# A change to a kernel

A Trainium2 kernel in raw Bass. Each change is traced through the code before it is run; then its result is given, and at the end why.

## The inputs

From the reference program:

~~~python
kernel_name = 'mk_flamingo_gated_d1_seqx_r2_16b317'
~~~

The reference program's inputs, by name, type and shape:

~~~text
x: float32 [16, 256, 1024]
ctx_1024: float32 [16, 256, 512]
mask_Bx1x2048_ff1: float32 [16, 1, 1024]
mask_Bx1x1024_ff1: float32 [16, 1, 512]
g_xattn: float32 [1]
g_ffn: float32 [1]
L0_xattn_wq: float32 [256, 256]
L0_xattn_bq: float32 [256]
L0_xattn_wk: float32 [256, 256]
L0_xattn_bk: float32 [256]
L0_xattn_wv: float32 [256, 256]
L0_xattn_bv: float32 [256]
L0_xattn_wo: float32 [256, 256]
L0_xattn_bo: float32 [256]
L0_xattn_gamma: float32 [256]
L0_xattn_beta: float32 [256]
L0_ffn_w1: float32 [1024, 1024]
L0_ffn_w3: float32 [1024, 1024]
L0_ffn_w2: float32 [1024, 1024]
L0_ffn_wr: float32 [8, 1024]
~~~

## The kernel

This version passes the check below. Parts that the changes do not touch are left out, as marked.

~~~python
from contextlib import ExitStack
import concourse.bass as bass
from concourse import mybir
ALU = mybir.AluOpType
ACT = mybir.ActivationFunctionType
AX = mybir.AxisListType
F32 = mybir.dt.float32
F16 = mybir.dt.float16
I32 = mybir.dt.int32
U32 = mybir.dt.uint32
RMAX = bass.bass_isa.ReduceOp.max
P = 128
NB = 16
S = 256
T = 1024
TC = 512
HD = 32
NE = 8
CH = S // P
TT = T // P
CT = TC // P
PAIRS = NB // 2
TOK = 2 * S
FT = T // P
KT = TOK // P
GROUPS = FT + 2 * KT
# ... lines 27 to 38 left out
def build(nc, a, out):
# ... lines 40 to 44 left out
    def need(eng, s, count):
        if isinstance(count, int) and count <= 0:
            return
        eng.wait_ge(s, count)
    def first_pair(j):
        return isinstance(j, int) and j == 0
    with ctx:
# ... lines 52 to 59 left out
        h1_hi = sb("h1_hi", [P, FT, TOK], F16)
        h1_lo = sb("h1_lo", [P, FT, TOK], F16)
# ... lines 62 to 67 left out
        ya = sb("ya", [P, CH, TC])
        y_hi = [x_hi[:, b, 0, :].rearrange("p (c t) -> p c t", c=CH) for b in range(2)]
        y_lo = [x_hi[:, b, 1, :].rearrange("p (c t) -> p c t", c=CH) for b in range(2)]
        ub = sb("ub", [P, 2, 2048])
        qk = [ub[:, b, :].rearrange("p (t n) -> p t n", t=CT) for b in range(2)]
# ... lines 73 to 75 left out
        act_t = sb("act_t", [P, 2, TOK])
        h2_hi = sb("h2_hi", [P, 2, TOK], F16)
        h2_lo = sb("h2_lo", [P, 2, TOK], F16)
# ... lines 79 to 83 left out
        bo_b = sb("bo_b", [P, S])
# ... lines 85 to 93 left out
        mtab = sb("mtab", [P, PAIRS, 56])
        mcur = sb("mcur", [P, 56])
        m1c = mcur[:, 0:16].rearrange("p (b t) -> p b t", b=2)
        m2c = mcur[:, 16:32].rearrange("p (b t) -> p b t", b=2)
        m2s = mcur[:, 32:48].rearrange("p (b t) -> p b t", b=2)
        mcc = mcur[:, 48:56].rearrange("p (b t) -> p b t", b=2)
        minus = sb("minus", [P, 8])
# ... lines 101 to 106 left out
        co = sb("co", [P, 4, 2])
# ... lines 108 to 115 left out
        ysc = sb("ysc", [P, 2, 4])
# ... lines 117 to 123 left out
        pspare = sb("pspare", [P, 1])
# ... lines 125 to 139 left out
        names = """y_in mrow_in w1a_in w1b_in w3a_in w3b_in small_in
# ... lines 141 to 143 left out
            mcur_set ln1_stat ln1_mv ln1_var ln1_rstd ln1_coef xs_ready xhi_ready xlo_ready mtmp_step xpre_ready
            y_max y_all y_clamp y_bits y_scale y_hi_set y_split
            qk_mm qk_evac q_ready sc_mm sm_copy sm_max sm_sub sm_exp sm_sum sm_rec s_ready
            t1_mm t1_evac mt_mm mt_hi mt_lo cb_mm cb_evac
            ub_part ub_ready e_mm e_xt u_ready u_stat cn_mv cn_var cn_rstd cn_mask cn_coef v_ready
# ... lines 149 to 153 left out
        sm = {n: sem(n) for n in names}
# ... lines 155 to 159 left out
        msk = act_t[:, 0, 0:P]
        mskc = act_t[0:NB * CT, 0, P:2 * P]
        vrow = act_t[0:6, 0, 2 * P:3 * P]
        vcol = act_t[:, 1, 0:6]
        graw = act_t[:, 1, 8:10]
        smalls = [(wn[:, 2 * n:2 * n + 2, :], a[w].rearrange("(c p) n -> p c n", p=P))
                  for n, w in enumerate(("wq", "wk", "wv", "wo"))]
        smalls += [(wrs, a["wr"]), (msk, a["mask"].rearrange("q o (t p) -> (q o t) p", p=P)),
                   (mskc, a["mask_cond"].rearrange("q o (t p) -> (q o t) p", p=P)),
                   (qkb_b[:, 0:S], a["bq"].partition_broadcast(P)), (qkb_b[:, S:2 * S], a["bk"].partition_broadcast(P)),
                   (bo_b[:, :], a["bo"].partition_broadcast(P)),
# ... lines 171 to 178 left out
        def _(sp):
            def load_x(j):
                for b in range(2):
                    need(sp, out_done[b], 16 * j)
                    need(sp, sm["xs2_ready"], 2 * j + b - 1)
                    sp.dma_start(xa[b], xd[2 * j + b]).then_inc(x_in[b], 16)
            def load_y(q):
                need(sp, sm["y_split"], q)
                sp.dma_start(ya[:, :, :], yd[q]).then_inc(sm["y_in"], 16)
            def load_mask(q):
                need(sp, sm["xpre_ready"], q)
                sp.dma_start(mrow[:, :], a["mask"][q, 0, :].partition_broadcast(P)).then_inc(sm["mrow_in"], 16)
            def store(j):
                for b in range(2):
                    q = 2 * j + b
                    need(sp, sm["x2_ready"], 4 * q + 4)
# ... lines 195 to 227 left out
        def _(pool):
            pool.memset(ident[:, :], 0.0)
            pool.memset(nhalf[:, :], -0.5)
            pool.memset(minus[:, :], -1.0)
# ... lines 232 to 240 left out
            def coefs(q, mvt, cot, n, eps, scale, what, used, mask=None):
                s_mv, s_var, s_rstd, s_coef = (sm[what + x] for x in ("_mv", "_var", "_rstd", "_coef"))
                pool.wait_ge(s_mv, q + 1)
                if used is not None:
                    need(pool, *used)
                pool.tensor_tensor(cot[:, 1, 0:n], mvt[:, 0:n, 0], minus[:, 0:n], ALU.mult)
                pool.tensor_scalar(cot[:, 0, 0:n], mvt[:, 0:n, 1], eps, scale ** -2, ALU.add, ALU.mult)\
                    .then_inc(s_var, 1)
                pool.wait_ge(s_var, q + 1)
                if mask is None:
                    pool.tensor_tensor(cot[:, 2, 0:n], cot[:, 0, 0:n], nhalf[:, 0:n], ALU.pow).then_inc(s_rstd, 1)
                else:
# ... lines 253 to 255 left out
                    pool.tensor_tensor(cot[:, 2, 0:n], cot[:, 4, 0:n], mask, ALU.mult).then_inc(s_rstd, 1)
                pool.wait_ge(s_rstd, q + 1)
                pool.tensor_tensor(cot[:, 3, 0:n], cot[:, 1, 0:n], cot[:, 2, 0:n], ALU.mult).then_inc(s_coef, 1)
# ... lines 259 to 281 stand in the diff
                            pool.wait_ge(sm["mrow_in"], 16 * (q + 1))
                            pool.wait_ge(sm["gcol_set"], 1)
                            need(pool, sm["xpre_ready"], q)
                        else:
                            pool.wait_ge(sm["mtmp_step"], 7 * q + 2 * n)
                        pool.tensor_tensor(mtmp[:, :], mrow[:, h], gcol[:, 1, c:c + 1].broadcast_to([P, TC]), ALU.mult)\
                            .then_inc(sm["mtmp_step"], 1)
# ... lines 289 to 296 stand in the diff
                    coefs(q, mv2, co2, CH, EPS, XS, "ln2", (sm["xs2_ready"], q))
            ln1(0)
            ln1(1)
            coefs(0, mvc, coc, 8, EPS, 1.0, "ws", None)
            largest(0, 2)
            for s in range(STAGES):
                attention(0, s)
                if s == 0:
                    largest(1, 0)
            largest(2, 1)
            with pool.Fori(0, PAIRS - 1) as i:
                for s in range(STAGES):
                    attention(i + 1, s)
        @block.tensor
        def _(pe):
            def prepare():
# ... lines 313 to 315 left out
                pe.transpose(fbk[0][:, P:P + NB * CT], mskc, ident[0:NB * CT, 0:NB * CT])
# ... lines 317 to 328 left out
            def weight(i):
# ... lines 330 to 336 left out
                need(pe, sm["w_lo"], i - 3 if i < 16 else i - 1)
# ... lines 338 to 341 left out
            def project(q, b, t):
                if t == 0:
                    pe.wait_ge(sm["y_split"], q + 1)
                if b == 0:
                    need(pe, sm["xt_lo_set"], 4 * q - 3 + t)
                elif t == 2:
                    pe.wait_ge(sm["sm_copy"], q)
                n = 0
                for c in range(CH):
                    for left, right in ((y_hi, wqk_hi), (y_hi, wqk_lo), (y_lo, wqk_hi)):
                        mm = pe.matmul(att[t][:, :], left[b][:, c, P * t:P * t + P], right[:, c, :],
                                       start=n == 0, stop=n == 5)
                        n += 1
                mm.then_inc(sm["qk_mm"], 1)
            def scores(q, b):
                pe.wait_ge(sm["q_ready"], CT * (q + 1))
                for g in range(CH):
                    for t in range(CT):
                        mm = pe.matmul(att[2][:, P * g:P * g + P], qk[b][:, t, P * g:P * g + P],
                                       qk[b][:, t, S + P * g:S + P * g + P], start=t == 0, stop=t == CT - 1)
                mm.then_inc(sm["sc_mm"], 1)
            def out_times_scores(q, b):
                pe.wait_ge(sm["s_ready"], q + 1)
                if b == 1:
                    pe.wait_ge(sm["cb_evac"], q)
                for g in range(CH):
                    mm = pe.matmul(att[3][:, S * g:S * g + S], sblk[:, b, g, :], wo_t[:, g, :], start=True, stop=True)
                mm.then_inc(sm["t1_mm"], 1)
            def times_value(q, b):
                pe.wait_ge(sm["t1_evac"], q + 1)
                need(pe, *((sm["sm_copy"], q + 2) if b == 0 else (sm["mt_lo"], q)))
                for c in range(CH):
                    for g in range(CH):
                        mm = pe.matmul(att[2][:, S * c:S * c + S], wv_n[:, g, P * c:P * c + P], t1[:, g, :],
                                       start=g == 0, stop=g == CH - 1)
                mm.then_inc(sm["mt_mm"], 1)
                for g in range(CH):
                    mm = pe.matmul(att[3][:, 0:S], bv_b[:, g, :], t1[:, g, :], start=g == 0, stop=g == CH - 1)
                mm.then_inc(sm["cb_mm"], 1)
            def long_product(q, b, t):
# ... lines 382 to 384 left out
                if t >= 4 or b == 1:
                    need(pe, sm["u_ready"], TT * q + t - 3)
                elif t >= 2:
# ... lines 388 to 398 left out
            def attention_back(q, b, n):
                pe.wait_ge(sm["v_ready"], TT * q + 4 * (n % 2) + 4)
                if b == 1:
                    need(pe, sm["x2_ready"], 4 * q + n - 3)
                else:
                    need(pe, sm["u_ready"], TT * (q + 1) + 5 + n)
# ... lines 405 to 408 left out
            def tokens_transposed(q, b, n):
                if n == 0:
                    pe.wait_ge(sm["xs2_ready"], q + 1)
                if b == 1:
                    need(pe, sm["xt_lo_set"], 4 * q + n - 3)
                else:
                    need(pe, sm["x2_ready"], 4 * (q + 1) + n + 1)
                for r in range(4):
                    t, c = 2 * n + r // 2, r % 2
                    mm = pe.transpose(att[n][:, P * r:P * r + P], xs[b][:, c, P * t:P * t + P], ident[:, :])
# ... lines 419 to 435 stand in the diff
                elif s in (12, 14) and d % 2 == 0:
                    b = (s - 12) // 2
                    tokens_transposed(2 * j + b, b, d // 2)
            def ffn(j, g, d):
                if g == GROUPS:
                    j, g = j + 1, 0
                bk = fbk[g % 2]
                if d == 0 and g == 0:
                    need(pe, sm["z_used"], GROUPS * j - 1)
                if d == 0 and g > 1:
                    need(pe, sm["z_used"], GROUPS * j + g - 1)
# ... lines 447 to 452 left out
                else:
                    if g == FT:
                        pe.wait_ge(sm["h_lo"], GROUPS * j + d + 1)
                    k, f = (g - FT) // 2, slice(TOK * (g % 2), TOK * (g % 2) + TOK)
                    tok = slice(P * k, P * k + P)
                    parts = ((h1_hi[:, d, tok], w3_hi[:, d, f]), (h1_hi[:, d, tok], w3_lo[:, d, f]),
                             (h1_lo[:, d, tok], w3_hi[:, d, f]))
# ... lines 460 to 470 left out
            def gated_sum(j, g):
                pe.wait_ge(sm["h_lo"], GROUPS * j + g + 1)
# ... lines 473 to 476 left out
                for m in range(4):
                    blk = 4 * (g % 2) + m
                    for n, h in enumerate((h2_hi, h2_lo)):
                        mm = pe.matmul(abk[:, 16 * blk:16 * blk + 16], h[:, g % 2, P * m:P * m + P], gts[:, k, :],
                                       start=g == FT and m == 0 and n == 0, stop=g == GROUPS - 1 and m == 3 and n == 1,
                                       skip_group_check=True)
                mm.then_inc(sm["acc_mm"], 1)
            def value_out(n):
# ... lines 485 to 487 left out
                need(pe, sm["w2_copy"], n - 3)
# ... lines 489 to 491 left out
            def group(j, g, ja=None, w3=False):
                for d in range(FT):
                    if w3 and g in W3_TR and d % 4 == 0:
                        for i in (0, 1):
                            weight(16 + 4 * (g - W3_TR[0]) + d // 2 + i)
                    if ja is not None:
                        attention(ja, g - 1, d)
                    ffn(j, g, d)
                if g == ROUTER:
                    if w3:
                        pe.wait_ge(sm["w_lo"], 32)
                    router(j)
                if FT < g <= GROUPS:
                    gated_sum(j, g - 1)
# ... lines 506 to 513 left out
            for s in range(STAGES):
# ... lines 515 to 517 left out
                for d in range(FT):
                    attention(0, s, d)
            pe.wait_ge(sm["w_lo"], 16)
            group(0, 0)
            for g in range(1, GROUPS + 1):
                group(0, g, 1, w3=True)
            with pe.Fori(0, PAIRS - 2) as i:
                for g in range(1, GROUPS + 1):
                    group(i + 1, g, i + 2)
            for g in range(1, GROUPS):
                group(PAIRS - 1, g)
# ... lines 529 to 534 left out
            gated_sum(PAIRS - 1, GROUPS - 1)
# ... lines 536 to 538 left out
        def _(act):
            def normed(q, b, c_, s_coef, s_done):
                act.wait_ge(s_coef, q + 1)
                for c in range(CH):
                    ins = act.activation(xs[b][:, c, :], xa[b][:, c, :], ACT.Identity,
                                         bias=c_[:, 3, c:c + 1], scale=c_[:, 2, c:c + 1])
                ins.then_inc(s_done, 1)
            for dst, src in smalls[:8]:
                act.dma_start(dst, src).then_inc(sm["small_in"], 16)
            for b in range(2):
                normed(b, b, co, sm["ln1_coef"], sm["xs_ready"])
# ... lines 550 to 552 left out
            for n in range(8):
                dst = wv_n[:, n - 4, :] if n in (4, 5) else ws[:, n, :]
                act.activation(dst, wn[:, n, :], ACT.Identity, bias=coc[:, 3, n:n + 1], scale=coc[:, 2, n:n + 1])\
                    .then_inc(sm["ws_norm"], 1)
            for n in range(3):
                act.wait_ge(sm["ws_tr"], n + 1)
                if n < 2:
                    act.activation(wqk_hi[:, n, :], att[n][:, :], ACT.Copy, scale=WS).then_inc(sm["ws_copy"], 1)
                else:
                    act.activation(wo_t[:, :, :], att[n][:, :].rearrange("p (c n) -> p c n", c=CH), ACT.Copy)\
# ... lines 563 to 565 left out
            act.activation(wr_t[:, :, 0:NE], fbk[1][:, 0:FT * NE].rearrange("p (d n) -> p d n", d=FT), ACT.Copy,
                           scale=sc[:, 2, 2:3]).then_inc(sm["wr_hi"], 1)
            def weight(i):
                dst, n, k = (w1_hi, w3_hi)[i // 16], i % 16, i // 16
                if n == 0:
                    act.wait_ge(sm["w_scale"], 2 + k)
                act.wait_ge(sm["w_tr"], 2 * (i // 2) + 2)
# ... lines 573 to 614 stand in the diff
                                       scale=coc[:, 2, t:t + 1]).then_inc(sm["v_ready"], 1)
                if s in (12, 14):
                    b, q = (s - 12) // 2, 2 * j + (s - 12) // 2
                    for n in range(4):
                        act.wait_ge(sm["g_mm"], 4 * q + n + 1)
                        act.activation(xt_hi[:, 2 * n:2 * n + 2, S * b:S * b + S],
                                       att[n][:, :].rearrange("p (t n) -> p t n", t=2), ACT.Copy)\
                            .then_inc(sm["xt_hi_set"], 1)
# ... lines 623 to 636 stand in the diff
                act.activation(gd[:, 1, :], gd[:, 0, :], ACT.Exp, scale=fs[:, 2:3]).then_inc(sm["rt_exp"], 1)
            def group(j, g, ja=None, w3=False):
                split = w3 and g in W3_TR
                if split:
# ... lines 641 to 668 stand in the diff
                        act.wait_ge(sm["w2_tr"], n + 1)
                        at = slice(512 * (n % 2), 512 * (n % 2) + 512)
                        act.activation(w2t[:, n // 2, at], att[n % 4][:, :], ACT.Copy).then_inc(sm["w2_copy"], 1)
        @block.vector
        def _(dve):
            def carry():
                dve.memset(spare[:, :], 0.0)
            def y_largest(q, b):
                dve.wait_ge(sm["y_in"], 16 * (q + 1))
                dve.tensor_reduce(ysc[:, b, 0:1], ya[:, :, :], AX.XY, ALU.max, apply_absolute_value=True)\
                    .then_inc(sm["y_max"], 1)
            def y_scale(q, b):
                dve.wait_ge(sm["y_all"], q + 1)
                dve.tensor_scalar(ysc[:, b, 0:1], ysc[:, b, 1:2], 1e-30, None, ALU.max).then_inc(sm["y_clamp"], 1)
                dve.wait_ge(sm["y_clamp"], q + 1)
                si = ysc[:, b, :].bitcast(I32)
                dve.tensor_scalar(si[:, 0:1], si[:, 0:1], 0x7F800000, None, ALU.bitwise_and).then_inc(sm["y_bits"], 1)
                dve.wait_ge(sm["y_bits"], q + 1)
                dve.tensor_scalar(si[:, 2:3], si[:, 0:1], -1.0, float(268 << 23), ALU.mult, ALU.add)
                dve.tensor_scalar(si[:, 3:4], si[:, 0:1], -float(24 << 23), None, ALU.add).then_inc(sm["y_scale"], 1)
            def y_low(q, b):
                dve.wait_ge(sm["y_hi_set"], q + 1)
                dve.scalar_tensor_tensor(out=y_lo[b], in0=ya[:, :, :], scalar=ysc[:, b, 2:3], in1=y_hi[b],
                                         op0=ALU.mult, op1=ALU.subtract).then_inc(sm["y_split"], 1)
            def scale_of(n, k, src, parts):
# ... lines 694 to 702 left out
                dve.tensor_scalar(si[:, 2:3], si[:, 0:1], -1.0, float(268 << 23), ALU.mult, ALU.add)
# ... lines 704 to 706 left out
            def prepare():
                dve.wait_ge(sm["small_in"], SMALL)
                for n in range(8):
                    ins = dve.bn_stats(bst2[:, n, :], wn[:, n, :])
                ins.then_inc(sm["ws_stat"], 1)
                dve.wait_ge(sm["ws_stat"], 1)
                for n in range(8):
                    ins = dve.bn_aggr(mvc[:, n, :], bst2[:, n, :])
                ins.then_inc(sm["ws_mv"], 1)
                dve.wait_ge(sm["mask_tr"], 1)
                dve.tensor_copy(vcol, fbk[0][:, 2 * P:2 * P + 6])
                dve.tensor_copy(mtab[:, :, 0:16], fbk[0][:, 0:P].rearrange("p (j n) -> p j n", j=PAIRS))
                dve.tensor_copy(mtab[:, :, 48:56], fbk[0][:, P:P + 64].rearrange("p (j n) -> p j n", j=PAIRS))\
                    .then_inc(sm["mask_copy"], 1)
                dve.wait_ge(sm["mask_copy"], 1)
                dve.tensor_tensor(mtab[:, :, 16:32], mtab[:, :, 0:16], mtab[:, :, 0:16], ALU.mult)
                dve.tensor_tensor(mtab[:, :, 48:56], mtab[:, :, 48:56], mtab[:, :, 48:56], ALU.mult)\
                    .then_inc(sm["mask_sq"], 1)
                dve.wait_ge(sm["mask_sq"], 1)
                dve.tensor_scalar(mtab[:, :, 32:48], mtab[:, :, 16:32], 1.0 / MS, None, ALU.mult)\
# ... lines 727 to 729 left out
                dve.tensor_scalar(gcol[:, :, :], vcol[:, 2:6].rearrange("p (a c) -> p a c", a=2), tg[:, 0:1], None, ALU.mult).then_inc(sm["gcol_set"], 1)
                dve.tensor_scalar(bo_b[:, :], bo_b[:, :], XS, None, ALU.mult)
                dve.wait_ge(sm["s_zero"], 1)
                for g in range(CH):
                    ins = dve.tensor_scalar(bv_b[:, g, :], bv_b[:, g, :], vcol[:, g:g + 1], None, ALU.mult)
                ins.then_inc(sm["bias_set"], 1)
# ... lines 736 to 738 left out
                y_largest(0, 0)
                for n in range(2):
                    dve.wait_ge(sm["ws_copy"], n + 1)
                    dve.scalar_tensor_tensor(out=wqk_lo[:, n, :], in0=att[n][:, :], scalar=WS, in1=wqk_hi[:, n, :],
                                             op0=ALU.mult, op1=ALU.subtract).then_inc(sm["ws_lo"], 1)
                y_scale(0, 0)
                dve.wait_ge(sm["wr_hi"], 1)
                dve.scalar_tensor_tensor(out=wr_t[:, :, NE:2 * NE],
                                         in0=fbk[1][:, 0:FT * NE].rearrange("p (d n) -> p d n", d=FT), scalar=sc[:, 2, 2:3], in1=wr_t[:, :, 0:NE], op0=ALU.mult, op1=ALU.subtract)\
                    .then_inc(sm["wr_lo"], 1)
            def largest_part(k, i):
                half = slice(4 * i, 4 * i + 4)
                dve.wait_ge(sm[f"w{1 + 2 * k}{'ab'[i]}_in"], 64)
                dve.tensor_reduce(wmx[:, k, half], (w1n, w3n)[k][:, half], AX.XY, ALU.max, apply_absolute_value=True)\
                    .then_inc(sm["w_part"], 1)
                if i == 1:
                    dve.wait_ge(sm["w_part"], 2 * k + 2)
                    scale_of(1 + k, k, wmx[:, k, :], P)
                    scales(k)
            def weight(i):
                (hi, lo), n, k = ((w1_hi, w1_lo), (w3_hi, w3_lo))[i // 16], i % 16, i // 16
# ... lines 760 to 762 left out
                dve.scalar_tensor_tensor(out=lo[:, n // 2, at], in0=bk[:, :], scalar=sc[:, k, 2:3],
                                         in1=hi[:, n // 2, at], op0=ALU.mult, op1=ALU.subtract)\
                    .then_inc(sm["w_lo"], 1)
            def scales(k):
                if k == 0:
                    dve.tensor_scalar(fs[:, 0:1], sc[:, 0, 3:4], 2.0 ** -11, None, ALU.mult)
                    dve.tensor_scalar(fs[:, 2:3], sc[:, 2, 3:4], 1.0 / XS, None, ALU.mult).then_inc(sm["fs_set"], 1)
                else:
                    dve.tensor_scalar(fs[:, 1:2], sc[:, 0, 3:4], sc[:, 1, 3:4], 2.0 ** 9, ALU.mult, ALU.mult)\
                        .then_inc(sm["fs_part"], 1)
                    dve.wait_ge(sm["fs_part"], 1)
                    dve.tensor_scalar(fs[:, 3:4], fs[:, 1:2], tg[:, 1:2], 2.0 ** 26, ALU.mult, ALU.mult)\
                        .then_inc(sm["fs_set"], 1)
            def ln1(j, b):
                q = 2 * j + b
                dve.wait_ge(x_in[b], 16 * (j + 1))
                need(dve, sm[("ln2_mv", "ln1_mv")[b]], q)
                for n in range(4):
                    ins = dve.bn_stats(bst[:, n, :], xa[b][:, n // 2, TC * (n % 2):TC * (n % 2) + TC])
                ins.then_inc(sm["ln1_stat"], 1)
                dve.wait_ge(sm["ln1_stat"], q + 1)
                need(dve, sm["ln1_coef"], q)
                carry()
                for c in range(CH):
                    ins = dve.bn_aggr(mv[:, c, :], bst[:, 2 * c:2 * c + 2, :])
                ins.then_inc(sm["ln1_mv"], 1)
            def x_high(q, b):
                dve.wait_ge(sm["xs_ready"], q + 1)
                dve.tensor_copy(x_hi[:, b], xs[b]).then_inc(sm["xhi_ready"], 1)
            def softmax(q, b):
                dve.wait_ge(sm["sc_mm"], q + 1)
                for h in range(4):
                    r = slice(HD * h, HD * h + HD)
                    ins = dve.tensor_copy(dg[r, :, :], att[2][r, 0:2 * P].rearrange("p (g n) -> p g n", g=CH)[:, :, r])
                ins.then_inc(sm["sm_copy"], 1)
                dve.wait_ge(sm["sm_copy"], q + 1)
                dve.tensor_reduce(dr[:, 0, :], dg[:, :, :], AX.X, ALU.max).then_inc(sm["sm_max"], 1)
                dve.wait_ge(sm["sm_max"], q + 1)
                dve.tensor_tensor(dg[:, :, :], dg[:, :, :], dr[:, 0, :].unsqueeze(2).broadcast_to([P, CH, HD]),
                                  ALU.subtract).then_inc(sm["sm_sub"], 1)
                dve.wait_ge(sm["sm_exp"], q + 1)
                dve.tensor_reduce(dr[:, 1, :], dg[:, :, :], AX.X, ALU.add).then_inc(sm["sm_sum"], 1)
                dve.wait_ge(sm["sm_sum"], q + 1)
                dve.reciprocal(dr[:, 2, :], dr[:, 1, :]).then_inc(sm["sm_rec"], 1)
                dve.wait_ge(sm["sm_rec"], q + 1)
                for h in range(4):
                    r = slice(HD * h, HD * h + HD)
                    ins = dve.tensor_tensor(sblk[r, b, :, r], dg[r, :, :],
                                            dr[r, 2, :].unsqueeze(2).broadcast_to([HD, CH, HD]), ALU.mult)
                ins.then_inc(sm["s_ready"], 1)
            def bias_tiles(q, b):
                dve.wait_ge(sm["ub_part"], q + 1)
                dve.wait_ge(sm["cb_evac"], q + 1)
                for t in range(TT):
                    ins = dve.scalar_tensor_tensor(out=u[b][:, t, :], in0=cb[:, b, :], scalar=m2c[:, b, t:t + 1],
                                                   in1=u[b][:, t, :], op0=ALU.mult, op1=ALU.add)
                ins.then_inc(sm["ub_ready"], 1)
            def attention_out(q, b):
                dve.wait_ge(sm["ub_ready"], q + 1)
                def stats(t):
                    dve.wait_ge(sm["u_ready"], TT * q + t + 1)
                    dve.bn_stats(bst2[:, t, :], u[b][:, t, :]).then_inc(sm["u_stat"], 1)
                for t in range(TT):
                    bk = att[t % 4]
                    dve.wait_ge(sm["e_mm"], TT * q + t + 1)
                    dve.tensor_tensor(u[b][:, t, :], u[b][:, t, :], bk[:, 0:S], ALU.add).then_inc(sm["e_xt"], 1)
                    if t > 0:
                        stats(t - 1)
                    dve.wait_ge(sm["e_xt"], TT * q + t + 1)
                    dve.scalar_tensor_tensor(out=u[b][:, t, :], in0=bk[:, S:2 * S], scalar=m2s[:, b, t:t + 1],
                                             in1=u[b][:, t, :], op0=ALU.mult, op1=ALU.add).then_inc(sm["u_ready"], 1)
                stats(TT - 1)
                dve.wait_ge(sm["u_stat"], TT * (q + 1))
                need(dve, sm["cn_coef"], q)
                carry()
                for t in range(TT):
                    ins = dve.bn_aggr(mvc[:, t, :], bst2[:, t, :])
                ins.then_inc(sm["cn_mv"], 1)
            def residual(q, b):
# ... lines 842 to 847 left out
                for n in range(4):
                    c, h = n // 2, slice(TC * (n % 2), TC * (n % 2) + TC)
                    dve.wait_ge(sm["f_mm"], 4 * q + n + 1)
                    dve.scalar_tensor_tensor(out=xa[b][:, c, h], in0=att[n][:, :], scalar=gcol[:, 0, c:c + 1],
                                             in1=xa[b][:, c, h], op0=ALU.mult, op1=ALU.add).then_inc(sm["x2_ready"], 1)
# ... lines 853 to 855 left out
                dve.wait_ge(sm["ln2_stat"], 4 * (q + 1))
                need(dve, sm["ln2_coef"], q)
                carry()
# ... lines 859 to 903 stand in the diff
                    b, q = (s - 12) // 2, 2 * j + (s - 12) // 2
                    for n in range(4):
                        dve.wait_ge(sm["xt_hi_set"], 4 * q + n + 1)
                        dve.tensor_tensor(xt_lo[:, 2 * n:2 * n + 2, S * b:S * b + S],
                                          att[n][:, :].rearrange("p (t n) -> p t n", t=2),
# ... lines 909 to 921 stand in the diff
                dve.wait_ge(sm["rt_mm"], j + 1)
                dve.tensor_copy(lg[:, :, :], rbk[:, 0:KT * 16].rearrange("p (k n) -> p k n", k=KT))\
                    .then_inc(sm["rt_copy"], 1)
# ... lines 925 to 928 left out
                for k in range(KT):
                    ins = dve.max(top[:, k, :], lgs[:, k, :])
                ins.then_inc(sm["rt_max"], 1)
                dve.wait_ge(sm["rt_max"], j + 1)
                dve.tensor_tensor(gd[:, 0, :], top[:, :, 1], top[:, :, 0], ALU.subtract).then_inc(sm["rt_gap"], 1)
                for k in range(KT):
                    ins = dve.max_index(topi[:, k, :], top[:, k, :], lgs[:, k, :])
                ins.then_inc(sm["rt_idx"], 1)
                dve.wait_ge(sm["rt_idx"], j + 1)
                dve.tensor_copy(topf[:, :, :], topi[:, :, 0:2]).then_inc(sm["rt_idx2"], 1)
            def gates(j):
# ... lines 940 to 944 left out
                for n, e in enumerate((e1t, e2t)):
                    ins = dve.tensor_tensor(e[:, :, :], iot[:, :].unsqueeze(1).broadcast_to([P, KT, NE]),
                                            topf[:, :, n].unsqueeze(2).broadcast_to([P, KT, NE]), ALU.is_equal)
                ins.then_inc(sm["rt_eq"], 1)
                dve.wait_ge(sm["rt_g1"], j + 1)
                dve.tensor_tensor(gd[:, 3, :], gd[:, 1, :], gd[:, 2, :], ALU.mult).then_inc(sm["rt_g2"], 1)
                dve.wait_ge(sm["rt_eq"], j + 1)
                dve.wait_ge(sm["rt_g2"], j + 1)
                for n, e in enumerate((e1t, e2t)):
                    ins = dve.tensor_tensor(e[:, :, :], e[:, :, :], gd[:, 2 + n, :].unsqueeze(2).broadcast_to([P, KT, NE]),
                                            ALU.mult)
                ins.then_inc(sm["rt_sel"], 1)
# ... lines 957 to 963 left out
            def group(j, g, ja=None, w3=False):
                split = w3 and g in W3_TR
                if g == ROUTER + 1:
                    gates(j)
                if split:
# ... lines 969 to 979 stand in the diff
                dve.wait_ge(sm["acc_mm"], 8 * (j + 1))
                dve.wait_ge(sm["acc_ready"], j + 1)
                dve.tensor_tensor(acc[:, :, :], acc[:, :, :], abk[:, 0:P].rearrange("p (k n) -> p k n", k=FT),
                                  ALU.add).then_inc(sm["acc_ready"], 1)
# ... lines 984 to 990 left out
                dve.wait_ge(sm["acc_ready"], PAIRS + 1 + h)
                dve.tensor_tensor(acs[:, blocks, :], acc[:, blocks, 0:NE], acc[:, blocks, NE:2 * NE], ALU.add)\
                    .then_inc(sm["acs_set"], 1)
# ... lines 994 to 1017 stand in the diff
            last_sums(1)
            dve.wait_ge(sm["row_in"], 16)
            dve.wait_ge(sm["fs_set"], 2)
            for h in range(2):
                dve.wait_ge(sm["fin_mm"], h + 1)
                at = slice(512 * h, 512 * h + 512)
                dve.scalar_tensor_tensor(out=out8[:, at], in0=att[h][0:NE, :], scalar=fs[0:NE, 3:4], in1=wrs[:, at],
                                         op0=ALU.mult, op1=ALU.add).then_inc(sm["fin_ready"], 1)
# ... lines 1026 to 1046 left out
~~~

## The check

Each version is built for the chip and then run in the instruction-level simulator with its race detector on. The run must end, and the outputs must be finite and agree with the reference within bounds. A version can fail by a data race, a semaphore race, a deadlock, NaN or inf, wrong values, a read of memory that it has not written, or a refusal by the build. The simulator fills memory that was never written with NaN and refuses most reads of bytes that still belong to an earlier tile.

## Change 1, to the kernel above

~~~diff
--- before.py
+++ after.py
@@ -259,23 +259,24 @@
             def largest(n, k):
                 pool.wait_ge(sm["w_max"], n + 1)
                 pool.partition_all_reduce(sc[:, k, 1:2], sc[:, k, 0:1], P, RMAX).then_inc(sm["w_all"], 1)
+            def y_largest(q, b):
+                pool.wait_ge(sm["y_max"], q + 1)
+                pool.tensor_tensor(pspare[:, :], minus[:, 0:1], minus[:, 0:1], ALU.mult)
+                pool.partition_all_reduce(ysc[:, b, 1:2], ysc[:, b, 0:1], P, RMAX).then_inc(sm["y_all"], 1)
             def ln1(q):
                 coefs(q, mv, co, CH, EPS, XS, "ln1", (sm["xs_ready"], q))
             def attention(j, s):
-                if s in (0, 1):
-                    b, q = s, 2 * j + s
-                    if s == 1 and not first_pair(j):
-                        ln1(q)
-                    pool.wait_ge(sm["y_max"], q + 1)
-                    pool.tensor_tensor(pspare[:, :], minus[:, 0:1], minus[:, 0:1], ALU.mult)
-                    pool.partition_all_reduce(ysc[:, b, 1:2], ysc[:, b, 0:1], P, RMAX).then_inc(sm["y_all"], 1)
-                    if s == 0 and not first_pair(j):
-                        ln1(q)
-                b, q = (s + 1) % 2, 2 * j + (s + 1) % 2
-                if s in (3, 4):
+                b, q = s % 2, 2 * j + s % 2
+                if s == 0:
+                    y_largest(q, b)
+                if s in (0, 1) and not first_pair(j):
+                    ln1(q)
+                if s == 1:
+                    y_largest(q, b)
+                if s in (2, 3):
                     pool.wait_ge(sm["xhi_ready"], q + 1)
                     pool.tensor_tensor(x_lo[:, b], xs[b], x_hi[:, b], ALU.subtract).then_inc(sm["xlo_ready"], 1)
-                if s in (5, 6):
+                if s in (4, 5):
                     for n in range(4):
                         c, h = n // 2, slice(TC * (n % 2), TC * (n % 2) + TC)
                         if n == 0:
@@ -289,8 +290,8 @@
                         pool.wait_ge(sm["mtmp_step"], 7 * q + 2 * n + 1)
                         pool.tensor_tensor(xa[b][:, c, h], xa[b][:, c, h], mtmp[:, :], ALU.add)\
                             .then_inc(sm["mtmp_step" if n < 3 else "xpre_ready"], 1)
-                if s in (8, 9):
-                    b, q = s - 8, 2 * j + s - 8
+                if s in (7, 8):
+                    b, q = s - 7, 2 * j + s - 7
                     coefs(q, mvc, coc, TT, EPS * XS * XS, 1.0, "cn", (sm["v_ready"], TT * q), m1c[:, b, :])
                 if s in (10, 11):
                     q = 2 * j + s - 10
@@ -419,17 +420,16 @@
                 mm.then_inc(sm["g_mm"], 1)
             def attention(j, s, d):
                 b = s % 2
-                if s == 1 and d >= 4:
-                    project(2 * j, 0, d - 4)
-                elif s == 3 and d % 2 == 0:
-                    project(2 * j + 1, 1, d // 2)
-                elif (s, d) in ((2, 3), (4, 0)):
-                    scores(2 * j + s // 2 - 1, s // 2 - 1)
-                elif s in (4, 5) and d == 4:
-                    out_times_scores(2 * j + s - 4, s - 4)
-                elif (s, d) in ((5, 0), (6, 2)):
-                    times_value(2 * j + s - 5, s - 5)
-                elif s in (8, 9):
+                if s in (0, 2) and d % 2 == 0:
+                    project(2 * j + s // 2, s // 2, d // 2)
+                elif s in (1, 3) and d == 0:
+                    scores(2 * j + s // 2, s // 2)
+                elif s in (3, 4) and d == 4:
+                    out_times_scores(2 * j + s - 3, s - 3)
+                elif (s, d) in ((4, 0), (5, 2)):
+                    times_value(2 * j + s - 4, s - 4)
+                elif s in (7, 8):
+                    b = s - 7
                     long_product(2 * j + b, b, d)
                 elif s in (10, 11) and d % 2 == 0:
                     attention_back(2 * j + b, b, d // 2)
@@ -573,42 +573,42 @@
                 bk = wbk[i % 4] if i < 16 else wbk[2 + i % 2]
                 act.activation(dst[:, n // 2, 512 * (n % 2):512 * (n % 2) + 512], bk[:, :], ACT.Copy,
                                scale=sc[:, k, 2:3]).then_inc(sm["w_hi"], 1)
+            def y_high(q, b):
+                act.wait_ge(sm["y_scale"], q + 1)
+                act.activation(y_hi[b], ya[:, :, :], ACT.Copy, scale=ysc[:, b, 2:3]).then_inc(sm["y_hi_set"], 1)
             def attention(j, s):
-                b, q = s % 2, 2 * j + s % 2
+                if s == 1:
+                    y_high(2 * j + 1, 1)
                 if s in (0, 2):
-                    b, q = s // 2, 2 * j + s // 2
-                    act.wait_ge(sm["y_scale"], q + 1)
-                    act.activation(y_hi[b], ya[:, :, :], ACT.Copy, scale=ysc[:, b, 2:3]).then_inc(sm["y_hi_set"], 1)
-                if s in (0, 1) and not first_pair(j):
-                    normed(2 * j + s, s, co, sm["ln1_coef"], sm["xs_ready"])
-                if s in (1, 3):
                     b, q = s // 2, 2 * j + s // 2
                     for t in range(CT):
                         act.wait_ge(sm["qk_evac"], CT * q + t + 1)
                         act.activation(qk[b][:, t, 0:S], qk[b][:, t, 0:S], ACT.Copy, scale=mcc[:, b, t:t + 1])\
                             .then_inc(sm["q_ready"], 1)
-                if s in (2, 4):
-                    q = 2 * j + s // 2 - 1
+                if s == 0 and not first_pair(j):
+                    normed(2 * j + 1, 1, co, sm["ln1_coef"], sm["xs_ready"])
+                if s in (1, 3):
+                    q = 2 * j + s // 2
                     act.wait_ge(sm["sm_sub"], q + 1)
                     act.activation(dg[:, :, :], dg[:, :, :], ACT.Exp, scale=SCORE).then_inc(sm["sm_exp"], 1)
-                if s in (6, 7):
+                if s in (5, 6):
                     for t in range(TT):
-                        ins = act.activation(u[s - 6][:, t, :], bo_b[:, :], ACT.Copy, scale=m1c[:, s - 6, t:t + 1])
+                        ins = act.activation(u[s - 5][:, t, :], bo_b[:, :], ACT.Copy, scale=m1c[:, s - 5, t:t + 1])
                     ins.then_inc(sm["ub_part"], 1)
-                if s in (5, 6):
-                    b, q = s - 5, 2 * j + s - 5
+                if s in (4, 5):
+                    b, q = s - 4, 2 * j + s - 4
                     act.wait_ge(sm["mt_mm"], q + 1)
                     act.activation(m_hi[:, b], att[2][:, :].rearrange("p (c n) -> p c n", c=CH), ACT.Copy, scale=MS)\
                         .then_inc(sm["mt_hi"], 1)
                     act.wait_ge(sm["cb_mm"], q + 1)
                     act.activation(cb[:, b, :], att[3][:, 0:S], ACT.Copy, scale=XS).then_inc(sm["cb_evac"], 1)
-                if s in (4, 5):
-                    q = 2 * j + s - 4
+                if s in (3, 4):
+                    q = 2 * j + s - 3
                     act.wait_ge(sm["t1_mm"], q + 1)
                     act.activation(t1[:, :, :], att[3][:, :].rearrange("p (c n) -> p c n", c=CH), ACT.Copy)\
                         .then_inc(sm["t1_evac"], 1)
-                if s in (9, 10):
-                    b, q = s - 9, 2 * j + s - 9
+                if s in (8, 9):
+                    b, q = s - 8, 2 * j + s - 8
                     act.wait_ge(sm["cn_coef"], q + 1)
                     for t in range(TT):
                         act.activation(u[b][:, t, :], u[b][:, t, :], ACT.Identity, bias=coc[:, 3, t:t + 1],
@@ -623,14 +623,14 @@
                 if s in (11, 12):
                     normed(2 * j + s - 11, s - 11, co2, sm["ln2_coef"], sm["xs2_ready"])
             def ffn(j, g):
-                first = g % GROUPS < FT
+                first = g < FT
                 act.wait_ge(sm["z_mm"], GROUPS * j + g + 1)
                 act.activation(act_t[:, g % 2, :], fbk[g % 2][:, :], ACT.Tanh,
                                scale=fs[:, 0:1] if first else fs[:, 1:2]).then_inc(sm["th_ready"], 1)
-                if FT + 2 <= g < GROUPS:
+                if g >= FT + 2:
                     act.wait_ge(sm["acc_mm"], 8 * j + g - FT - 1)
                 act.wait_ge(sm["z_used"], GROUPS * j + g + 1)
-                act.activation(h1_hi[:, g % GROUPS, :] if first else h2_hi[:, g % 2, :], act_t[:, g % 2, :], ACT.Copy,
+                act.activation(h1_hi[:, g, :] if first else h2_hi[:, g % 2, :], act_t[:, g % 2, :], ACT.Copy,
                                scale=H1S if first else H2S).then_inc(sm["h_hi"], 1)
             def gates(j):
                 act.wait_ge(sm["rt_gap"], j + 1)
@@ -641,28 +641,33 @@
                     for i in (0, 1):
                         weight(16 + 4 * (g - W3_TR[0]) + i)
                 if ja is not None:
-                    attention(ja, g - 1)
+                    if g == 0:
+                        y_high(2 * ja, 0)
+                    else:
+                        attention(ja, g - 1)
                 if split:
                     for i in (2, 3):
                         weight(16 + 4 * (g - W3_TR[0]) + i)
                 if w3 and g == FT:
                     act.wait_ge(sm["fs_set"], 2)
                 ffn(j, g)
+                if ja is not None and g == 0:
+                    normed(2 * ja, 0, co, sm["ln1_coef"], sm["xs_ready"])
                 if g == ROUTER:
                     gates(j)
+            y_high(0, 0)
             for s in range(STAGES):
                 if s in W1_TR:
                     for i in range(4):
                         weight(4 * (s - W1_TR[0]) + i)
                 attention(0, s)
             act.wait_ge(sm["fs_set"], 1)
-            group(0, 0)
-            for g in range(1, GROUPS + 1):
+            for g in range(GROUPS):
                 group(0, g, 1, w3=True)
             with act.Fori(0, PAIRS - 2) as i:
-                for g in range(1, GROUPS + 1):
+                for g in range(GROUPS):
                     group(i + 1, g, i + 2)
-            for g in range(1, GROUPS):
+            for g in range(GROUPS):
                 group(PAIRS - 1, g)
                 if g >= FT:
                     for n in (2 * (g - FT), 2 * (g - FT) + 1):
@@ -859,45 +864,38 @@
                 for c in range(CH):
                     ins = dve.bn_aggr(mv2[:, c, :], bst[:, 2 * c:2 * c + 2, :])
                 ins.then_inc(sm["ln2_mv"], 1)
+            def masks(j):
+                need(dve, sm["cn_coef"], 2 * j)
+                need(dve, sm["q_ready"], 2 * CT * j)
+                dve.tensor_copy(mcur[:, :], mtab[:, j, :]).then_inc(sm["mcur_set"], 1)
+                dve.wait_ge(sm["mcur_set"], j + 1)
             def attention(j, s):
-                if s == 0:
-                    need(dve, sm["cn_coef"], 2 * j)
-                    need(dve, sm["q_ready"], 2 * CT * j)
-                    dve.tensor_copy(mcur[:, :], mtab[:, j, :]).then_inc(sm["mcur_set"], 1)
-                    dve.wait_ge(sm["mcur_set"], j + 1)
-                if s == 0:
-                    if not first_pair(j):
-                        y_largest(2 * j, 0)
-                        y_scale(2 * j, 0)
-                        ln1(j, 0)
-                    y_low(2 * j, 0)
-                if s == 1 and not first_pair(j):
-                    ln1(j, 1)
-                if s in (1, 3):
+                if s in (0, 2):
                     b, q = s // 2, 2 * j + s // 2
                     for t in range(CT):
                         dve.wait_ge(sm["qk_mm"], CT * q + t + 1)
                         dve.scalar_tensor_tensor(out=qk[b][:, t, :], in0=att[t][:, :], scalar=ysc[:, b, 3:4],
                                                  in1=qkb_b[:, :], op0=ALU.mult, op1=ALU.add).then_inc(sm["qk_evac"], 1)
+                if s == 0:
+                    if not first_pair(j):
+                        ln1(j, 1)
+                    y_largest(2 * j + 1, 1)
+                    y_scale(2 * j + 1, 1)
+                if s in (1, 3):
+                    softmax(2 * j + s // 2, s // 2)
                 if s == 1:
-                    y_largest(2 * j + 1, 1)
-                if s == 2:
-                    y_scale(2 * j + 1, 1)
-                if s in (2, 4):
-                    softmax(2 * j + s // 2 - 1, s // 2 - 1)
-                if s == 2:
                     y_low(2 * j + 1, 1)
-                if s in (2, 3):
-                    x_high(2 * j + s - 2, s - 2)
-                if s in (6, 7):
-                    bias_tiles(2 * j + s - 6, s - 6)
+                if s in (1, 2):
+                    x_high(2 * j + s - 1, s - 1)
                 if s in (5, 6):
-                    b, q = s - 5, 2 * j + s - 5
+                    bias_tiles(2 * j + s - 5, s - 5)
+                if s in (4, 5):
+                    b, q = s - 4, 2 * j + s - 4
                     dve.wait_ge(sm["mt_hi"], q + 1)
                     dve.scalar_tensor_tensor(out=m_lo[:, b], in0=att[2][:, :].rearrange("p (c n) -> p c n", c=CH), scalar=MS,
                                              in1=m_hi[:, b], op0=ALU.mult, op1=ALU.subtract).then_inc(sm["mt_lo"], 1)
-                if s in (8, 9):
-                    attention_out(2 * j + s - 8, s - 8)
+                if s in (7, 8):
+                    attention_out(2 * j + s - 7, s - 7)
                 if s in (10, 11):
                     residual(2 * j + s - 10, s - 10)
                 if s in (12, 14):
@@ -909,13 +907,13 @@
                                           xt_hi[:, 2 * n:2 * n + 2, S * b:S * b + S], ALU.subtract)\
                             .then_inc(sm["xt_lo_set"], 1)
             def ffn(j, g):
-                buf, first = act_t[:, g % 2, :], g % GROUPS < FT
+                buf, first = act_t[:, g % 2, :], g < FT
                 dve.wait_ge(sm["th_ready"], GROUPS * j + g + 1)
                 dve.scalar_tensor_tensor(out=buf, in0=buf, scalar=1.0, in1=fbk[g % 2][:, :], op0=ALU.add, op1=ALU.mult)\
                     .then_inc(sm["z_used"], 1)
                 dve.wait_ge(sm["h_hi"], GROUPS * j + g + 1)
-                hi = h1_hi[:, g % GROUPS, :] if first else h2_hi[:, g % 2, :]
-                lo = h1_lo[:, g % GROUPS, :] if first else h2_lo[:, g % 2, :]
+                hi = h1_hi[:, g, :] if first else h2_hi[:, g % 2, :]
+                lo = h1_lo[:, g, :] if first else h2_lo[:, g % 2, :]
                 dve.scalar_tensor_tensor(out=lo, in0=buf, scalar=H1S if first else H2S, in1=hi,
                                          op0=ALU.mult, op1=ALU.subtract).then_inc(sm["h_lo"], 1)
             def top_two(j):
@@ -969,11 +967,22 @@
                     for i in (0, 1):
                         weight(16 + 4 * (g - W3_TR[0]) + i)
                 if ja is not None:
-                    attention(ja, g - 1)
+                    if g == 0:
+                        y_largest(2 * ja, 0)
+                        y_scale(2 * ja, 0)
+                        y_low(2 * ja, 0)
+                    else:
+                        attention(ja, g - 1)
                 if split:
                     for i in (2, 3):
                         weight(16 + 4 * (g - W3_TR[0]) + i)
                 ffn(j, g)
+                if g == 0:
+                    if not first_pair(j):
+                        add_sums(j - 1)
+                    if ja is not None:
+                        masks(ja)
+                        ln1(ja, 0)
                 if g == ROUTER:
                     top_two(j)
             def add_sums(j):
@@ -994,24 +1003,24 @@
             ln1(0, 0)
             ln1(0, 1)
             prepare()
+            y_low(0, 0)
+            masks(0)
+            largest_part(0, 0)
             for s in range(STAGES):
                 if s in W1_TR:
                     for i in range(4):
                         weight(4 * (s - W1_TR[0]) + i)
                 attention(0, s)
-                if s in (0, 1):
-                    largest_part(0, s)
+                if s == 0:
+                    largest_part(0, 1)
                 if s in (12, 14):
                     largest_part(1, (s - 12) // 2)
-            group(0, 0)
-            for g in range(1, GROUPS + 1):
+            for g in range(GROUPS):
                 group(0, g, 1, w3=True)
-            add_sums(0)
             with dve.Fori(0, PAIRS - 2) as i:
-                for g in range(1, GROUPS + 1):
+                for g in range(GROUPS):
                     group(i + 1, g, i + 2)
-                add_sums(i + 1)
-            for g in range(1, GROUPS - 1):
+            for g in range(GROUPS - 1):
                 group(PAIRS - 1, g)
             last_sums(0)
             ffn(PAIRS - 1, GROUPS - 1)
~~~

### Trace

1. Hunks in order, no judgement.
- Pool: the y reduction becomes `y_largest(q, b)`; ln1 order in stages 0 and 1 restated; x_lo moves to stages 2, 3; the mrow/mtmp update of xa to 4, 5; the "cn" coefs to 7, 8. Semaphores y_max, y_all, xhi_ready, mtmp_step, v_ready.
- Tensor: project in stages 0 and 2, scores (1,0) and (3,0), out_times_scores (3,4), (4,4), times_value (4,0), (5,2), long_product 7, 8. Banks att[0..3].
- Scalar attention: `y_high` split off; q scaling, exp, bias, m_hi, cb, t1 and the cn normalisation one stage earlier.
- Scalar ffn: the `g % GROUPS` indexing goes. Scalar group: g == 0 runs y_high before ffn and normed after; loops become `range(GROUPS)`.
- Vector attention: `masks` split off; qk evacuation in 0, 2; ln1(j,1), y_largest and y_scale of the odd batch in stage 0; softmax 1, 3; y_low stage 1; x_high, bias_tiles, m_lo and attention_out one stage earlier.
- Vector ffn and group: g == 0 handles y, add_sums, masks, ln1(ja,0).
- Vector prologue: y_low(0,0), masks(0), largest_part(0,0) before the stages, largest_part(0,1) after stage 0; loops become `range(GROUPS)`, the last pair's `range(GROUPS - 1)`.

2. Pool prologue, which the diff does not alter: `ln1(0)`, `ln1(1)`, `coefs(0, mvc, coc, 8, ...)`, `largest(0, 2)`, then `attention(0, s)` with `if s == 0: largest(1, 0)` after it. Stage 0 now calls `y_largest(0, 0)`: waits y_max >= 1, gives y_all = 1. Stage 1 skips ln1 for the first pair and calls `y_largest(1, 1)`: waits y_max >= 2, gives y_all = 2. Between them stands `largest(1, 0)`, whose first instruction is `pool.wait_ge(sm["w_max"], n + 1)`, thus w_max >= 2.

3. Tensor order on pair 0: project(0), scores(0), project(1), scores(1), out_times_scores(0), times_value(0), out_times_scores(1), times_value(1), long products. This is the earlier order, only earlier against ffn. Is att[2] free for project(1), t = 2? `pe.wait_ge(sm["sm_copy"], q)` with q = 1 needs softmax(0)'s copy. att[3] for t1 is free because scores(1) waited q_ready 8, each behind a qk_evac. times_value(0) waits sm_copy 2 before it overwrites att[2]. These bank reuses hold. For long_product, `b = s - 7` replaces the default parity, so stage 7 takes batch 0. Some of its waits are left out; they count q, not stages.

4. Prologue startup on Vector: ln1(0,0), ln1(0,1), prepare. Prepare ends with `y_largest(0, 0)` (y_max 1), wqk_lo, `y_scale(0, 0)` (waits y_all 1), wr_lo. Pool reaches y_all 1 after largest(0, 2), whose w_max 1 must come from prepare's left-out lines. Then `y_low(0, 0)` waits y_hi_set 1; Scalar gives it in `y_high(0, 0)` before its stage loop, after wr_hi. No loop there.

5. masks(0): `need(dve, sm["cn_coef"], 0)` and q_ready 0 emit nothing; mcur is written, mcur_set = 1. Then `largest_part(0, 0)`: waits w1a_in 64, reduces into wmx, w_part = 1. Its `if i == 1` branch is not taken, so `scale_of` is not called here.

6. Vector stage 0 for pair 0. qk evacuation waits qk_mm 1..4; PE project(0) waits y_split 1, given by y_low(0,0), and its xt_lo_set counts are <= 0. So it proceeds. ln1 is skipped. `y_largest(1, 1)`: waits y_in 32; the y load of q = 1 needs y_split 1, which is met. y_max becomes 2.

7. Next in the same stage: `y_scale(2 * j + 1, 1)` starts with `dve.wait_ge(sm["y_all"], q + 1)`, thus y_all >= 2. Who can give it? Only Pool's y_largest increments y_all in the printed code, and the second increment is in Pool stage 1, behind largest(1, 0) and its w_max >= 2.

8. Who gives w_max 2? `largest(n, k)` pairs with `scale_of(1 + k, k, ...)`, n = 1 for k = 0. That call stands in `largest_part(k, i)` only under `if i == 1`. For k = 0 that is `largest_part(0, 1)`, now called by `if s == 0:` after `attention(0, s)` returns, hence after the y_scale wait in Vector's own stream. The body of scale_of around w_max is left out, but its call precedes neither step 5 nor step 6. Could prepare supply two counts? The largest(0, 2) indexing uses w_max 1 for it, and a second count there would let Pool reduce sc[:, 0] before wmx for w1 is complete; nothing printed suggests it.

9. Was the loop open in the passing version? There Vector ran y_largest(1,1) in stage 1, then largest_part(0, 1), and only in stage 2 `y_scale(1, 1)`. So w_max 2 came before the y_all 2 wait. Moving y_scale ahead closed the cycle:
Vector waits y_all 2 -> Pool stands at w_max 2 -> Vector's later largest_part(0, 1). Both queues are in order; neither wait can be skipped. Scalar then stops too: y_high(1,1) waits y_scale 2, and PE project(1) waits y_split 2.

10. Remaining places, briefly. In the steady loop Pool has no largest between stages: its y_largest(2j), ln1(2j), ln1(2j+1), y_largest(2j+1) matches Vector's g = 0 and stage 0 order. ffn index with g = 0 of pair j+1 equals the former g = 16 of pair j: z_mm count 16(j+1)+1 either way. Dropping g = 16 on Scalar and Vector drops stage 15, for which no branch is printed. y_hi[0] overwriting x_hi comes after Scalar's g_mm waits, which follow the long products on PE. None of these is reached before the stall.

11. Weighing: the only fault found is the startup cycle, certain on every schedule because it uses only in-order streams and counts. No value or race fault is seen before it. The forecast is that the run does not end: Vector is stuck at y_all >= 2 in stage 0 of pair 0, Pool at w_max >= 2. The residual doubt is the left-out body that increments w_max.

Verdict before the run: it deadlocks (chance of passing: 3 in 100).

### Result

The version deadlocked.

~~~text
DeadlockException: Deadlock detected!
simulate(): machine quiescent with 69 timeline(s) still parked — deadlock:
  core 0 I-225: parked on SemWait { wait: SyncWait { sync_type: semaphore, id: 115, ant_name: Some("w_max"), wait_mode: sem_ge_imm, wait_value: Some(2), wait_reg: None }, receive_overhead_ns: 35 }
  core 0 I-3544: parked on SemWait { wait: SyncWait { sync_type: semaphore, id: 158, ant_name: Some("y_scale"), wait_mode: sem_ge_imm, wait_value: Some(2), wait_reg: None }, receive_overhead_ns: 8 }
[cut]
~~~

## Trying a fix

Steps 7 to 9 found it: the `w_max` >= 2 line is Pool's `largest(1, 0)`, and `y_scale` >= 2 is Scalar's `y_high(1, 1)`; the rest is cut. Pool must supply `y_all` 2 before waiting for `w_max` 2, which keeps the new Vector order.

~~~diff
--- before.py
+++ after.py
@@ -303,5 +303,5 @@
             for s in range(STAGES):
                 attention(0, s)
-                if s == 0:
+                if s == 1:
                     largest(1, 0)
             largest(2, 1)
~~~

Pool now meets `y_max` 2, gives `y_all` 2, and only then waits for `w_max` 2, which is the order in which Vector supplies them. Vector's later `largest_part(0, 1)` likely waits for Pool's reply in the left-out body, and Pool is then free to give it. The counts stay the same. The steady loop never ran, so a hidden race or missing wait there is the remaining risk; the printed waits seem to cover it. Chance of passing: 84 in 100.

The patched version passed the check.

The run confirms that the reordered Pool prologue ends the deadlock, and that the steady loop which the forecast held open passes the simulator's check; the patched version was not run on a chip. The patch cures the fault and keeps all of Vector's new order. It gives up only the earlier place of `largest(1, 0)` on Pool. Moving `largest_part(0, 1)` before Vector's stage 0 is another place to mend, untested. The reply awaited inside `scale_of` was a guess at left-out lines, marked as likely.

## Why change 1 failed

The deciding rule comes from the code: each engine's stream meets its waits in program order, so a wait cannot be met by work that stands behind it. Before the change, `largest_part(0, 1)` stood in Vector's stream ahead of `y_scale(1, 1)`, which protected these lines.

A chip would hang as well by the same counts (not run there); the Trainium skill's page "Debugging Trainium Hangs" lists an unsatisfiable set of semaphore waits as a cause of hangs.

The trace in hindsight. The trace's forecast was right. Steps 7 and 8 decided it, and they hold. Step 8 rested on the left-out body of `scale_of` and on left-out lines of prepare; the message settles that `w_max` did not reach 2. Step 4 also relied on left-out lines for the first `w_max`. Step 10's view of the steady loop fits the patched version, which keeps those lines and passed.

To carry over. When a wait on one engine moves ahead of that engine's own later work, list what the partner engine must pass before it gives the awaited count, prologue-only calls between stages included, and check that none of it depends on the work now behind the wait.
